# A change to a kernel

A Trainium2 kernel in raw Bass. Each change is traced through the code before it is run; then its result is given, and at the end why.

## The inputs

The reference program's inputs, by name, type and shape:

~~~text
L0_attn_x: float32 [16, 1024, 256]
L0_attn_q_w: float32 [256, 256]
L0_attn_q_b: float32 [256]
L0_attn_k_w: float32 [256, 256]
L0_attn_k_b: float32 [256]
L0_attn_v_w: float32 [256, 256]
L0_attn_v_b: float32 [256]
L0_attn_o_w: float32 [256, 256]
L0_attn_o_b: float32 [256]
L0_ffn_w_gate: float32 [704, 256]
L0_ffn_w_up: float32 [704, 256]
L0_ffn_w_down: float32 [256, 704]
L0_c: float32 [16, 256]
L0_wmod: float32 [256, 1536]
~~~

## The kernel

This version passes the check below. Parts that the changes do not touch are left out, as marked.

~~~python
import itertools
import math
from contextlib import ExitStack
import concourse.bass as bass
from concourse import mybir
ALU = mybir.AluOpType
ACT = mybir.ActivationFunctionType
AX = mybir.AxisListType
F32 = mybir.dt.float32
BF16 = mybir.dt.bfloat16
I32 = mybir.dt.int32
U32 = mybir.dt.uint32
P = 128
BANK = 512
B, S, D = 16, 1024, 256
H, HD = 16, 16
G = 4
NG = H // G
T = S // P
C = D // P
FF = 704
FH = FF // 2
GU = 2 * FF // P
FC = -(-FF // P)
BLOCK = 16
EPS = 1e-5
SPLIT = 6 * HD
KS = SPLIT + 6
KT = KS + 3
Q_PARTS = (0, 0, 0, 1, 1, 2)
K_PARTS = (0, 1, 2, 0, 1, 0)
VW = HD + 1
# ... lines 33 to 37 left out
PART_SLOT = (0, 1, 2, 0)
P_SLOTS = 3
NPAIR = T // 2
STEPS = [(kt, c) for c in range(2) for kt in range((c + 1) * T // 2)]
NS = len(STEPS)
# ... lines 43 to 63 left out
        self.bank, self.before, self.holder = {}, {}, {}
    def add(self, engine, event, cost, due, *after, lag=0.06, ring=None, takes=None, lock=None, banks=0, holder=None):
        self.jobs[engine, event] = (cost, due, [a for a in after if a], lag, ring, takes, lock, banks)
        if banks:
            self.holder[event] = holder or (self.RINGS[ring][1], event)
    def settle(self):
        jobs, done, free = self.jobs, {}, {e: 0.0 for e in self.order}
# ... lines 71 to 147 left out
        self.done = done
        self.rings = filled
        return self
def plan():
    p = Plan()
    L = 240.0
    def pe(event, cost, due, *after, ring, on, takes_cost, then=(), lock=None, banks=1):
# ... lines 155 to 169 stand in the diff
        last = None
        for u in range(4):
# ... lines 172 to 187 left out
    def maxima(b, at):
        n, last = 0, ("PE", ("S", b - 1, NG - 1, NT - 1))
        for g in range(NG):
            for j, (qt, _, heads) in enumerate(TILES):
# ... lines 192 to 198 stand in the diff
                n += heads * w
            old = ("MT", b, g - 1) if g else ("MT", b - 1, NG - 1)
# ... lines 201 to 226 left out
            normalise(b, g, due)
    def normalise(b, g, due):
# ... lines 229 to 247 stand in the diff
        for r in range(NPAIR):
            pe(("O", b, r), 1.75, at + 2.0 + r, ("POOL", ("MUL", b, 0)), ("POOL", ("MUL", b, 1)), ("POOL", ("WG", b)),
# ... lines 250 to 252 left out
        for r in range(NPAIR):
# ... lines 254 to 260 stand in the diff
            p.add("POOL", ("XQ", b, r), 2.6, due + 6, ("DVE", ("XQ", b, r)), takes="Q")
            pe(("XT", b, r), 0.55, due + 8, ("POOL", ("XQ", b, r)), ("PE", ("UP", *tile(2 * r - 3))),
               ring="A", on="ACT", takes_cost=0.59)
            for t in (2 * r, 2 * r + 1):
# ... lines 265 to 272 left out
                p.add("DVE", ("HR", b, t), 1.75, late + 4, ("DVE", ("UP", b, t)), ("DVE", ("HQ", *tile(t - 1))))
                p.add("DVE", ("HQ", b, t), 3.15, late + 6, ("DVE", ("HR", b, t)), ring="Q")
                p.add("POOL", ("HQ", b, t), 3.4, late + 8, ("DVE", ("HQ", b, t)), takes="Q")
                for k in range(2):
                    pe(("HT", b, t, k), 0.55 if k == 0 else 0.3, late + 12, ("POOL", ("HQ", b, t)),
                       ("PE", ("HT", b, t, 0)) if k else None, ("PE", ("DN", *tile(t - 2))), ring="A", on="ACT",
                       takes_cost=0.59 if k == 0 else 0.38)
                pe(("DN", b, t), 2.75, late + 14, ("ACT", ("HT", b, t, 1)), ("PE", ("DN", *tile(t - 1))), ring="D", on="DVE",
# ... lines 281 to 286 stand in the diff
        attention(b, b * L)
# ... lines 288 to 297 stand in the diff
    start_slope = 2.0 ** (-8.0 / H)
# ... lines 299 to 301 left out
    with ExitStack() as ctx:
        def sb(name, shape, dt=F32):
            return ctx.enter_context(nc.sbuf_tensor(name, shape, dt))
        def sem(name):
            return ctx.enter_context(nc.semaphore(name))
        banks = ctx.enter_context(nc.psum_tensor("banks", [P, Plan.BANKS * BANK], F32))
        qa = [sb(f"qa{g}", [P, G, S], BF16) for g in range(NG)]
        ka = [sb(f"ka{g}", [P, G, S], BF16) for g in range(NG)]
        arena = sb("arena", [P, P_SLOTS * G * BANK])
# ... lines 311 to 313 left out
        xa = sb("xa", [P, T, D])
# ... lines 315 to 317 left out
        featT = sb("featT", [P, C, S])
# ... lines 319 to 332 left out
        wqT, wkT, wvT, woT, wog = (sb(n, [P, C, D]) for n in ("wqT", "wkT", "wvT", "woT", "wog"))
        wguT = sb("wguT", [P, C, 2 * FF])
        wdT = sb("wdT", [P, FC, D])
        bqc, bkc = sb("bqc", [P, C]), sb("bkc", [P, C])
        bv_row, bo_row = sb("bv_row", [P, D]), sb("bo_row", [P, D])
        modc = sb("modc", [P, 2 * C, B])
        mask = sb("mask", [P, S], BF16)
        maskT = sb("maskT", [P, P], BF16)
        ident, identb = sb("ident", [P, P]), sb("identb", [P, P], BF16)
        stats = sb("stats", [P, T, 6])
        mv, rs = ([sb(f"{n}{k}", shape) for k in range(2)] for n, shape in (("mv", [P, T, 2]), ("rs", [P, T])))
# ... lines 344 to 347 left out
        topT = [sb(f"topT{n}", [3 * G * T, P], BF16) for n in range(2)]
# ... lines 349 to 356 stand in the diff
        csT = arena[:, D:D + C * B].rearrange("p (c n) -> p c n", c=C)
        mod = arena[0:B, 2 * D:8 * D].rearrange("p (a f) -> p a f", a=6)
        gate_abs = arena[0:B, 8 * D:9 * D]
        slope_row = xb[0][0:1, 0:8 * H].rearrange("p (a n) -> p a n", a=8)
# ... lines 361 to 368 stand in the diff
        o_free = sem("o_free")
        sums_in, rsums_ready, rsums_out, rsumT_in = sem("sums_in"), sem("rsums_ready"), sem("rsums_out"), sem("rsumT_in")
        outputs_in, normal = sem("outputs_in"), sem("normal")
        va_ready = sem("va_ready")
        x_in, ga_in, ffn_rows_in = sem("x_in"), sem("ga_in"), sem("ffn_rows_in")
        xr_in = [sem(f"xr_in{r}") for r in range(NPAIR)]
        stored = [sem(f"stored{r}") for r in range(NPAIR)]
        xn_ready = sem("xn_ready")
# ... lines 377 to 384 left out
        w_in = [sem(f"w_in{n}") for n in range(5)]
        pool_set, mask_set, ident_set, tiny_set, slope_in, cs_ready = (
# ... lines 387 to 393 stand in the diff
        def bank(event):
            first, number = PLAN.bank[event]
            return banks[:, first * BANK:(first + number) * BANK]
        in_a, in_d, in_q = NUMBER["A"], NUMBER["D"], NUMBER["Q"]
        block = ctx.enter_context(nc.Block())
        @block.sync
        def _(sp):
            sp.dma_start(c_sb[:, :], cond).then_inc(w_in[0], 16)
# ... lines 402 to 431 stand in the diff
                kind, b = e[0], e[1]
# ... lines 433 to 440 left out
                elif kind == "XIN":
                    r = e[2]
# ... lines 443 to 449 stand in the diff
                    sp.wait_ge(x2_done, b * T + 2 * r + 2)
# ... lines 451 to 454 left out
                elif kind == "MOVE":
# ... lines 456 to 463 left out
                    for r, part in enumerate(order):
                        sp.dma_start(dst[r * HD:(r + 1) * HD, :, :], src[half:half + 64, part, :]).then_inc(part_in[u, g], 16)
                elif kind == "TOP":
# ... lines 467 to 472 stand in the diff
                    sp.wait_ge(o_free, 2 * n + 2)
                    if kind == "DEN":
                        if n:
                            sp.wait_ge(rsums_ready, n)
                        sp.dma_start(sums[:, :], oT[HD:P:P // G, :]).then_inc(sums_in, 16)
# ... lines 478 to 483 stand in the diff
                                         oT[P // G * h:P // G * h + HD, :]).then_inc(outputs_in, 16)
# ... lines 485 to 504 left out
        def _(pe):
            def open_setup(e):
                if e in SETUP_A and SETUP_A.index(e) >= 2:
                    pe.wait_ge(a_free, SETUP_A.index(e) - 1)
                if e in SETUP_D and SETUP_D.index(e) >= 2:
                    pe.wait_ge(d_free, SETUP_D.index(e) - 1)
                return setup_bank(e)
            def open_banks(e, a=(), d=()):
                for sem, number, setup, read in ((a_free, in_a, SETUP_A, a), (d_free, in_d, SETUP_D, d)):
                    before = [number.get(o, 0) if o else len(setup) for o in PLAN.before[e]]
                    done = max(before + [number[r] for r in read])
                    if done:
                        pe.wait_ge(sem, done)
                copied = [(o[1] * NG + o[2]) * 2 + o[3] + 1 for o in PLAN.before[e] if o and o[0] == "CO"]
                if copied:
# ... lines 520 to 570 stand in the diff
                    if kind == "T":
# ... lines 572 to 604 left out
                    elif kind == "S":
# ... lines 606 to 608 left out
                        ps = open_banks(e)
# ... lines 610 to 615 stand in the diff
                                      start=True, stop=False, skip_group_check=True)
# ... lines 617 to 639 left out
                    elif kind == "U":
# ... lines 641 to 644 left out
                        for c in range(C):
# ... lines 646 to 653 stand in the diff
                                mm = pe.matmul(ps[:, t * D:(t + 1) * D], featT[:, c, (4 * half + t) * P:(4 * half + t + 1) * P],
# ... lines 655 to 668 left out
                    elif kind == "XT":
# ... lines 670 to 677 left out
                        mm.then_inc(a_full, 1)
                    elif kind in ("GA", "UP"):
# ... lines 680 to 686 stand in the diff
                            mm.then_inc(a_full, 1)
# ... lines 688 to 695 left out
                    elif kind == "HT":
# ... lines 697 to 699 left out
                        for j in range(4 if k == 0 else FC - 4):
                            mm = pe.transpose(ps[:, j * P:(j + 1) * P], hid[t % 2][:, (4 * k + j) * P:(4 * k + j + 1) * P],
                                              ident[:, :])
# ... lines 703 to 749 stand in the diff
                    if kind == "CO":
# ... lines 751 to 753 left out
                        if n:
                            act.wait_ge(outputs_in, 64 * n)
# ... lines 756 to 761 stand in the diff
                        _, _, g, s, j = e
                        _, w = span(s)
# ... lines 764 to 769 stand in the diff
                        nc.scalar.activation(probs[:, s % P_SLOTS, j * heads:(j + 1) * heads, 0:w],
                                             ps[:, 0:heads * w].rearrange("p (h q) -> p h q", h=heads), ACT.Exp).then_inc(a_free, 1)
# ... lines 772 to 776 left out
                    elif kind == "U":
# ... lines 778 to 781 left out
                        act.wait_ge(a_full, full)
# ... lines 783 to 788 stand in the diff
                    elif kind == "GA":
# ... lines 790 to 792 left out
                    elif kind == "HT":
                        _, _, t, k = e
                        nch = 4 if k == 0 else FC - 4
                        act.wait_ge(a_full, full)
                        nc.scalar.copy(hqT[t % 2][:, 4 * k:4 * k + nch, :],
# ... lines 798 to 806 stand in the diff
        def _(pool):
            nc.gpsimd.memset(ident[:, :], 0.0).then_inc(mask_set, 1)
# ... lines 809 to 812 left out
            for m in (ident, identb):
                nc.gpsimd.affine_select(out=m[:, :], in_=m[:, :], compare_op=ALU.not_equal, fill=1.0, base=0,
                                        pattern=[[-1, P]], channel_multiplier=1).then_inc(ident_set, 1)
            nc.gpsimd.affine_select(out=mask[:, S - P:S], in_=mask[:, S - P:S], compare_op=ALU.is_ge, fill=MASKED, base=0,
# ... lines 817 to 835 stand in the diff
                    for g in (0, 1):
# ... lines 837 to 850 left out
            def run():
                for e in PLAN.order["POOL"]:
# ... lines 853 to 855 left out
                    elif kind == "OB":
# ... lines 857 to 862 stand in the diff
                            pool.wait_ge(d_full, in_d["O", b - 1, NPAIR - 1])
# ... lines 864 to 895 left out
        def _(dve):
            steps = itertools.count(1)
            def step(ins):
                ins.then_inc(vector_step, 1)
                dve.wait_ge(vector_step, next(steps))
            def rsqrt(k):
                var, y = mv[k][:, :, 1], rs[k][:, :]
                v, a = ve[:, :], tn[:, :]
                step(nc.vector.tensor_scalar(v, var, EPS, None, ALU.add))
                step(nc.vector.tensor_scalar(y.bitcast(I32), v.bitcast(I32), -0.5, RSQRT_GUESS, ALU.mult, ALU.add))
                for _ in range(3):
                    step(nc.vector.tensor_tensor(a, y, y, ALU.mult))
                    step(nc.vector.scalar_tensor_tensor(out=a, in0=a, scalar=-0.5, in1=v, op0=ALU.mult, op1=ALU.mult))
                    step(nc.vector.scalar_tensor_tensor(out=y, in0=a, scalar=1.5, in1=y, op0=ALU.add, op1=ALU.mult))
            def moments(k, src, t0, n):
                for t in range(t0, t0 + n):
                    ins = nc.vector.bn_stats(stats[:, t, :], src[:, t, :])
                step(ins)
# ... lines 914 to 919 stand in the diff
                step(nc.vector.tensor_reduce(am, blocks(src), AX.X, ALU.max, apply_absolute_value=True))
# ... lines 921 to 929 left out
            def quantise(tile, n):
                nb = n // BLOCK
                m, am, sc, iv = tm[0][:, 0:n], amax["H"][:, 0:nb], scales["H"][0][:, 0:nb], inv["H"][:, 0:nb]
                block_scales(tile, am, sc, iv)
                step(round_to_grid(tile, iv, m))
                step(nc.vector.tensor_tensor(tile, tile, m, ALU.subtract))
                return nc.vector.tensor_tensor(blocks(tile), blocks(tile), spread(sc), ALU.mult)
            def run():
                for e in PLAN.order["DVE"]:
# ... lines 939 to 977 left out
                    elif kind == "N1":
                        dve.wait_ge(x_in, b * 16 + 16)
                        moments(0, xa, 4 * e[2], 4)
# ... lines 981 to 994 stand in the diff
                            ins = nc.vector.tensor_tensor(va[:, t + j, :, 0:HD], ps[:, j, :, :],
# ... lines 996 to 1063 left out
            nc.vector.memset(slope_row[:, 6, 0:6:2], 1.0)
            step(nc.vector.memset(slope_row[:, 7, 1:6:2], 1.0))
# ... lines 1066 to 1084 stand in the diff
                step(nc.vector.tensor_scalar(gate_abs, gate_abs, 0.25, None, ALU.max))
                step(nc.vector.tensor_scalar(mod[:, k, :], mod[:, k, :], 0.0, 2.0, ALU.is_ge, ALU.mult))
# ... lines 1087 to 1110 stand in the diff
    return float(np.float32(v))
def bf16(v):
# ... lines 1113 to 1143 left out
~~~

## The check

Each version is built for the chip and then run in the instruction-level simulator with its race detector on. The run must end, and the outputs must be finite and agree with the reference within bounds. A version can fail by a data race, a semaphore race, a deadlock, NaN or inf, wrong values, a read of memory that it has not written, or a refusal by the build. The simulator fills memory that was never written with NaN and refuses most reads of bytes that still belong to an earlier tile.

## Change 1, to the kernel above

~~~diff
--- before.py
+++ after.py
@@ -155,15 +155,14 @@
         p.add("PE", event, cost, due, *after, lag=0.22, ring=ring, lock=lock, banks=banks)
         p.add(on, event, takes_cost, due, ("PE", event), *then, takes=ring)
     def projections(b, at):
-        early = b == 0
         if b:
             p.add("SP", ("XA", b), 0.7, at, ("POOL", ("SPL", b - 1, 3)), lag=7.0)
-        for h in range(2):
-            p.add("DVE", ("N1", b, h), 2.4, at + 0.05 * L, ("SP", ("XA", b)) if b else None,
-                  ("DVE", ("N3", b - 1, 1)) if b else None, ("DVE", ("N1", b, 0)) if h else None)
-        p.add("DVE", ("N2", b), 2.2, at + 0.06 * L, ("DVE", ("N1", b, 1)))
-        for h in range(2):
-            p.add("DVE", ("N3", b, h), 1.75, at + 0.07 * L + h, ("DVE", ("N2", b)), ("DVE", ("N3", b, 0)) if h else None)
+            for h in range(2):
+                p.add("DVE", ("N1", b, h), 2.4, at + 0.05 * L, ("SP", ("XA", b)), ("DVE", ("N3", b - 1, 1)),
+                      ("DVE", ("N1", b, 0)) if h else None)
+            p.add("DVE", ("N2", b), 2.2, at + 0.06 * L, ("DVE", ("N1", b, 1)))
+            for h in range(2):
+                p.add("DVE", ("N3", b, h), 1.75, at + 0.07 * L + h, ("DVE", ("N2", b)), ("DVE", ("N3", b, 0)) if h else None)
         for c in range(C):
             for hf in range(2):
                 pe(("TR", b, c, hf), 0.5, at + 0.08 * L + c, ("DVE", ("N3", b, 1)), ("PE", ("V", b - 1, 1)), ring="A", on="ACT", takes_cost=0.8)
@@ -192,7 +191,8 @@
                 w = (qt + 1) * P
                 due = at + L * n / (NG * sum(h * (q + 1) * P for q, _, h in TILES)) - 30.0
                 pe(("S", b, g, j), 0.65 if qt == 0 else heads * (cols(w) + 0.11) if w <= BANK else cols(BANK) + cols(w - BANK), due, last,
-                   *((("SP", ("MOVE", b, u, g)) for u in (2 * (g // 2), 2 * (g // 2) + 1)) if j == 0 else ()),
+                   *([("SP", ("MOVE", b, u, g)) for u in (2 * (g // 2), 2 * (g // 2) + 1)]
+                     + [("DVE", ("QROW", b, g)), ("ACT", ("KROW", b, g))] if j == 0 else ()),
                    ring="D", on="DVE", takes_cost=(0.2 if w <= BANK else 0.33) + 1.042e-3 * w * heads, banks=-(-heads * tile_pitch(heads, w) // BANK),
                    then=(("DVE", ("SM", b, g - 1) if g else ("SM", b - 1, NG - 1)),) if j == 0 else ())
                 last = ("PE", ("S", b, g, j))
@@ -229,19 +229,32 @@
         old = (b, g - 1) if g else (b - 1, NG - 1)
         done = [("ACT", ("CO", b, g, c)) for c in range(2)]
         p.add("SP", ("DEN", b, g), 0.7, due, *done, ("DVE", ("RD", *old)), lag=4.0)
-        p.add("SP", ("NUM", b, g), 2.6, due + 1, *done, ("PE", ("O", b - 1, NPAIR - 1)), lag=7.0)
+        p.add("SP", ("NUM", b, g), 2.6, due + 1, *done, ("PE", ("O", b - 1, NPAIR - 1)), ("PE", ("WT", 0, GU // 2)), lag=7.0)
         p.add("DVE", ("RD", b, g), 0.4, due, ("SP", ("DEN", b, g)), ("SP", ("RDW", *old)))
         p.add("SP", ("RDW", b, g), 0.7, due, ("DVE", ("RD", b, g)), ("SP", ("RBC", *old)), lag=6.0)
         p.add("SP", ("RBC", b, g), 0.7, due, ("SP", ("RDW", b, g)), ("POOL", ("MUL", b, g // 2 - 1) if g >= 2 else ("MUL", b - 1, C - 1)), lag=7.0)
         if g % 2:
             p.add("POOL", ("MUL", b, g // 2), 2.4, due + 10.0, *((("SP", (k, b, n)) for n in (g - 1, g) for k in ("NUM", "RBC"))))
+    def weights():
+        for n in range(GU // 2 + 1):
+            p.add("DVE", ("WQ", 0, n), 5.1, 60.0 + 16.0 * n, ("DVE", ("WQ", 0, n - 1)), ring=None)
+            pe(("WT", 0, n), 1.1, 66.0 + 16.0 * n, ("DVE", ("WQ", 0, n)), ("PE", ("WT", 0, n - 1)), ring="A", on="ACT", takes_cost=0.6)
+        p.add("SP", ("DOWN", 0), 0.7, 120.0, ("PE", ("WT", 0, 3)), ("DVE", ("WQ", 0, GU // 2)), lag=5.0)
+        for m in range(C):
+            p.add("DVE", ("WQ", 0, GU // 2 + 1 + m), 6.3, 160.0 + 16.0 * m, ("SP", ("DOWN", 0)), ("DVE", ("WQ", 0, GU // 2 + m)))
+            for k in range(2):
+                pe(("WD", 0, m, k), 0.8, 166.0 + 16.0 * m, ("DVE", ("WQ", 0, GU // 2 + 1 + m)), ("PE", ("WD", 0, m, 0)) if k else ("PE", ("WD", 0, m - 1, 1)),
+                   ring="A", on="ACT", takes_cost=0.6)
+        for g in range(NG):
+            p.add("DVE", ("QROW", 0, g), 2.8, -30.0 + 20.0 * g, ("DVE", ("QROW", 0, g - 1)))
+            p.add("ACT", ("KROW", 0, g), 3.6, -30.0 + 20.0 * g, ("ACT", ("KROW", 0, g - 1)))
     def residual(b, at):
         p.add("SP", ("GROW", b), 0.7, at, ("POOL", ("WG", b - 1)), lag=3.0)
         p.add("POOL", ("OB", b), 0.75, at + 10.0, ("SP", ("GROW", b)), ("POOL", ("FOLD", b - 1, NPAIR - 1)))
         p.add("POOL", ("WG", b), 1.3, at + 12.0, ("POOL", ("OB", b)), ("PE", ("O", b - 1, NPAIR - 1)))
         p.add("SP", ("FROW", b), 0.7, at + L, ("POOL", ("RES", b - 1, T - 1)), lag=3.0)
         for r in range(NPAIR):
-            p.add("SP", ("XIN", b, r), 0.7, at + L * (r + 2) / NPAIR, ("SP", ("OUT", b - 1, r)), lag=3.0)
+            p.add("SP", ("XIN", b, r), 0.7, at + L * (r + 2) / NPAIR, ("SP", ("OUT", b - 1, r)) if b else ("PE", ("WD", 0, C - 1, 1)), lag=3.0)
             p.add("POOL", ("FOLD", b, r), 1.3, at + L * (r + 2) / NPAIR, ("SP", ("XIN", b, r)), ("POOL", ("OB", b)),
                   ("POOL", ("FOLD", b, r - 1)) if r else None)
     def feed_forward(b, at):
@@ -254,7 +267,7 @@
             due = first + r * every
             pair = lambda n: (b, r + n) if r + n >= 0 else (b - 1, r + n + NPAIR)
             tile = lambda t: (b, t) if t >= 0 else (b - 1, t + T)
-            p.add("DVE", ("LN", b, r), 2.6, due, ("DVE", ("LR", b)), ("SP", ("FROW", b)), ("PE", ("XT", *pair(-2))),
+            p.add("DVE", ("LN", b, r), 2.6, due, ("DVE", ("LR", b)), ("ACT", ("WT", 0, GU // 2)), ("ACT", ("WD", 0, C - 1, 1)), ("SP", ("FROW", b)), ("PE", ("XT", *pair(-2))),
                   ("DVE", ("HQ", *tile(2 * r - 3))))
             p.add("DVE", ("XR", b, r), 1.35, due + 2, ("DVE", ("LN", b, r)), ("DVE", ("XQ", *pair(-1))))
             p.add("DVE", ("XQ", b, r), 2.75, due + 4, ("DVE", ("XR", b, r)), ring="Q")
@@ -281,6 +294,7 @@
                    takes_cost=0.47, then=(("POOL", ("RES", *tile(t - 2))),))
                 p.add("POOL", ("RES", b, t), 0.8, late + 16, ("DVE", ("DN", b, t)), ("POOL", ("RES", *tile(t - 1))))
             p.add("SP", ("OUT", b, r), 0.7, due + every, ("POOL", ("RES", b, 2 * r + 1)), lag=3.5)
+    weights()
     for b in range(B):
         projections(b, (b - 1) * L)
         maxima(b, b * L - L / NG)
@@ -288,10 +302,8 @@
         residual(b, b * L)
         feed_forward(b, (b + 1) * L)
     return p.settle()
-SETUP = ([("CT",)] + [("MM", n) for n in range(3)] + [("MC",)]
-         + [("WT", n) for n in range(-(-GU // 2))] + [("WD", m, k) for m in range(C) for k in range(2)])
-SETUP_A = [e for e in SETUP if e[0] in ("CT", "MC", "WT", "WD")]
-SETUP_D = [e for e in SETUP if e[0] == "MM"]
+SETUP_A = [("CT",), ("MC",)]
+SETUP_D = [("MM", n) for n in range(3)]
 PLAN = plan()
 NUMBER = {r: {e: n for n, e in enumerate(setup + PLAN.rings[r], 1)} for r, setup in (("A", SETUP_A), ("D", SETUP_D), ("Q", []))}
 def adaln_block(nc, x, wq, bq, wk, bk, wv, bv, wo, bo, w_gu, w_down, cond, w_mod, out):
@@ -349,8 +361,8 @@
         amax, inv = ({k: sb(n + k, [P, w // BLOCK]) for k, w in (("X", 2 * D), ("H", FF))} for n in ("amax", "inv"))
         scales = {k: [sb(f"scale{k}{n}", [P, w // BLOCK]) for n in range(2)] for k, w in (("X", 2 * D), ("H", FF))}
         tiniest = sb("tiniest", [P, FF // BLOCK])
-        w_mod_sb = qa[0][:, 0:3, :].rearrange("p a n -> p (a n)").bitcast(F32)
-        w_mod_sb2 = qa[1][:, 0:3, :].rearrange("p a n -> p (a n)").bitcast(F32)
+        w_mod_sb = wguT[:, :, :].rearrange("p c n -> p (c n)")[:, 0:6 * D]
+        w_mod_sb2 = wdT[:, :, :].rearrange("p c n -> p (c n)")
         wraw = xr[:, :, :].rearrange("p t f -> p (t f)")
         wraw2 = onT[:, :, :].rearrange("p c q -> p (c q)")
         c_sb = arena[0:B, 0:D]
@@ -361,8 +373,8 @@
         slope_col = xb[1][:, 0:H]
         is_a, is_b = (xb[1][:, H + n:H + n + 1] for n in range(2))
         pos_a = oT[:, :]
-        pos_b = featT[:, 0, :]
-        ones = featT[:, 1, :]
+        pos_b = arena[:, 10 * D:14 * D]
+        ones = arena[:, 14 * D:18 * D]
         a_full, a_free = sem("a_full"), sem("a_free")
         d_full, d_free = sem("d_full"), sem("d_free")
         pv_done = sem("pv_done")
@@ -387,7 +399,7 @@
             sem(n) for n in ("pool_set", "mask_set", "ident_set", "tiny_set", "slope_in", "cs_ready"))
         banks_clear, pad_clear, rows_out = sem("banks_clear"), sem("pad_clear"), sem("rows_out")
         ones_set, pos_ready, key_rows = sem("ones_set"), sem("pos_ready"), sem("key_rows")
-        mod_ready, static_rows, wq_ready = (sem(n) for n in ("mod_ready", "static_rows", "wq_ready"))
+        norm_ready, mod_ready, static_rows, wq_ready = (sem(n) for n in ("norm_ready", "mod_ready", "static_rows", "wq_ready"))
         def setup_bank(event):
             n = SETUP_A.index(event) % 2 if event in SETUP_A else 2 + SETUP_D.index(event) % 2
             return banks[:, n * BANK:(n + 1) * BANK]
@@ -402,30 +414,26 @@
             sp.dma_start(w_mod_sb, w_mod[0:P, :]).then_inc(w_in[0], 16)
             sp.dma_start(w_mod_sb2, w_mod[P:2 * P, :]).then_inc(w_in[0], 16)
             sp.dma_start(xa[:, :, :], x[0].rearrange("(t p) f -> p t f", p=P)).then_inc(x_in, 16)
+            for dst, src in ((wqT, wq), (wkT, wk)):
+                sp.dma_start(dst[:, :, :], src.rearrange("(c p) n -> p c n", p=P)).then_inc(w_in[2], 16)
+            for dst, src in ((bqc, bq), (bkc, bk)):
+                sp.dma_start(dst[:, :], src).then_inc(w_in[2], 16)
+            sp.wait_ge(tiny_set, 1)
+            sp.dma_start(slope_col[SPLIT:KS, :], slope_row[0:1, 0:6, :]).then_inc(slope_in, 16)
+            sp.dma_start(is_a[SPLIT:KS, :], slope_row[0:1, 6, 0:6]).then_inc(slope_in, 16)
+            sp.dma_start(is_b[SPLIT:KS, :], slope_row[0:1, 7, 0:6]).then_inc(slope_in, 16)
+            for dst, src in ((wvT, wv), (woT, wo)):
+                sp.dma_start(dst[:, :, :], src.rearrange("(c p) n -> p c n", p=P)).then_inc(w_in[4], 16)
+            for dst, src in ((bv_row, bv), (bo_row, bo)):
+                sp.dma_start(dst[:, :], src.broadcast_to((P, D))).then_inc(w_in[4], 16)
             sp.dma_start(wraw[:, 0:8 * D].rearrange("p (n k) -> p n k", k=D),
                          w_gu[0:8 * P, :].rearrange("(n p) k -> p n k", p=P)).then_inc(w_in[1], 16)
             sp.dma_start(wraw2[:, 0:3 * D].rearrange("p (n k) -> p n k", k=D),
                          w_gu[8 * P:GU * P, :].rearrange("(n p) k -> p n k", p=P)).then_inc(w_in[1], 16)
-            for dst, src in ((wqT, wq), (wkT, wk), (wvT, wv), (woT, wo)):
-                sp.dma_start(dst[:, :, :], src.rearrange("(c p) n -> p c n", p=P)).then_inc(w_in[2], 16)
-            for dst, src in ((bqc, bq), (bkc, bk)):
-                sp.dma_start(dst[:, :], src).then_inc(w_in[2], 16)
-            for dst, src in ((bv_row, bv), (bo_row, bo)):
-                sp.dma_start(dst[:, :], src.broadcast_to((P, D))).then_inc(w_in[2], 16)
-            sp.wait_ge(tiny_set, 1)
-            sp.dma_start(slope_col[SPLIT:KS, :], slope_row[0:1, 0:6, :]).then_inc(slope_in, 16)
-            sp.dma_start(is_a[SPLIT:KS, :], slope_row[0:1, 6, 0:6]).then_inc(slope_in, 16)
-            sp.dma_start(is_b[SPLIT:KS, :], slope_row[0:1, 7, 0:6]).then_inc(slope_in, 16)
             sp.wait_ge(mod_ready, 1)
             for n, src in enumerate((2, 4, 3, 5)):
                 sp.dma_start(rows_dram[:, n * D:(n + 1) * D], mod[:, src, :]).then_inc(rows_out, 16)
-            sp.wait_ge(wq_ready, 6)
-            sp.wait_ge(a_full, in_a["WT", 3])
-            sp.dma_start(wraw[:, 0:2 * FF].rearrange("p (m k) -> p m k", m=C),
-                         w_down.rearrange("(m p) k -> p m k", p=P)).then_inc(w_in[3], 16)
             sp.wait_ge(rows_out, 64)
-            sp.wait_ge(static_rows, H)
-            sp.wait_ge(key_rows, NG)
             def batch_tiles(a, b, r):
                 return a[b].rearrange("(t p) f -> p t f", p=P)[:, 2 * r:2 * r + 2, :]
             for e in PLAN.order["SP"]:
@@ -443,7 +451,7 @@
                     if b:
                         sp.wait_ge(stored[r], b * 16)
                     else:
-                        sp.wait_ge(a_full, in_a["WD", C - 1, 1])
+                        sp.wait_ge(a_full, in_a["WD", 0, C - 1, 1])
                     sp.dma_start(xr[:, 2 * r:2 * r + 2, :], batch_tiles(x, b, r)).then_inc(xr_in[r], 16)
                 elif kind == "OUT":
                     r = e[2]
@@ -467,6 +475,11 @@
                     g = e[2]
                     sp.wait_ge(d_free, in_d["MT", b, g])
                     sp.dma_start(qa[g][KS:KT, :, :], topT[g % 2][:, :]).then_inc(top_in[g], 16)
+                elif kind == "DOWN":
+                    sp.wait_ge(wq_ready, GU // 2 + 1)
+                    sp.wait_ge(a_full, in_a["WT", 0, 3])
+                    sp.dma_start(wraw[:, 0:2 * FF].rearrange("p (m k) -> p m k", m=C),
+                                 w_down.rearrange("(m p) k -> p m k", p=P)).then_inc(w_in[3], 16)
                 elif kind in ("DEN", "NUM"):
                     g = e[2]
                     n = b * NG + g
@@ -478,6 +491,8 @@
                     else:
                         if b:
                             sp.wait_ge(d_full, in_d["O", b - 1, NPAIR - 1])
+                        else:
+                            sp.wait_ge(a_full, in_a["WT", 0, GU // 2])
                         half = 64 * (g % 2)
                         for h in range(G):
                             sp.dma_start(onT[half + HD * h:half + HD * (h + 1), g // 2, :],
@@ -520,51 +535,26 @@
                     pe.wait_ge(o_free, max(copied))
                 return bank(e)
             def setup():
-                for e in SETUP:
-                    kind = e[0]
-                    if kind == "CT":
-                        ps = open_setup(e)
-                        pe.wait_ge(banks_clear, 1)
-                        pe.wait_ge(ident_set, 4)
-                        pe.wait_ge(cs_ready, 1)
-                        for c in range(C):
-                            mm = pe.transpose(ps[:, c * B:(c + 1) * B], c_sb[:, c * P:(c + 1) * P], ident[0:B, 0:B])
-                        mm.then_inc(a_full, 1)
-                    elif kind == "MM":
-                        ps = open_setup(e)
-                        pe.wait_ge(w_in[0], 48)
-                        pe.wait_ge(a_free, in_a["CT",])
-                        for c, w in enumerate((w_mod_sb, w_mod_sb2)):
-                            mm = pe.matmul(ps[0:B, 0:BANK], csT[:, c, :], w[:, e[1] * BANK:(e[1] + 1) * BANK],
-                                           start=(c == 0), stop=(c == C - 1))
-                        mm.then_inc(d_full, 1)
-                    elif kind == "MC":
-                        ps = open_setup(e)
-                        pe.wait_ge(mod_ready, 1)
-                        for k in range(2 * C):
-                            src = mod[:, 1 - k // C, (k % C) * P:(k % C + 1) * P]
-                            mm = pe.transpose(ps[:, k * B:(k + 1) * B], src, ident[0:B, 0:B])
-                        mm.then_inc(a_full, 1)
-                    elif kind == "WT":
-                        ps = open_setup(e)
-                        pe.wait_ge(wq_ready, e[1] + 1)
-                        tiles = 2 if 2 * e[1] + 1 < GU else 1
-                        for c in range(C):
-                            for j in range(tiles):
-                                t = 2 * e[1] + j
-                                src = wraw[:, t * D:(t + 1) * D] if t < 8 else wraw2[:, (t - 8) * D:(t - 7) * D]
-                                mm = pe.transpose(ps[:, (c * tiles + j) * P:(c * tiles + j + 1) * P],
-                                                  src[:, c * P:(c + 1) * P], ident[:, :])
-                        mm.then_inc(a_full, 1)
-                    elif kind == "WD":
-                        _, m, k = e
-                        ps = open_setup(e)
-                        pe.wait_ge(wq_ready, 7 + m)
-                        for j in range(4 if k == 0 else FC - 4):
-                            a = m * FF + (4 * k + j) * P
-                            z = min(a + P, (m + 1) * FF)
-                            mm = pe.transpose(ps[0:z - a, j * P:(j + 1) * P], wraw[:, a:z], ident[:, :])
-                        mm.then_inc(a_full, 1)
+                ps = open_setup(("CT",))
+                pe.wait_ge(banks_clear, 1)
+                pe.wait_ge(ident_set, 4)
+                pe.wait_ge(cs_ready, 1)
+                for c in range(C):
+                    mm = pe.transpose(ps[:, c * B:(c + 1) * B], c_sb[:, c * P:(c + 1) * P], ident[0:B, 0:B])
+                mm.then_inc(a_full, 1)
+                pe.wait_ge(w_in[0], 48)
+                pe.wait_ge(a_free, in_a["CT",])
+                for n in range(3):
+                    ps = open_setup(("MM", n))
+                    for c, w in enumerate((w_mod_sb, w_mod_sb2)):
+                        mm = pe.matmul(ps[0:B, 0:BANK], csT[:, c, :], w[:, n * BANK:(n + 1) * BANK], start=(c == 0), stop=(c == C - 1))
+                    mm.then_inc(d_full, 1)
+                ps = open_setup(("MC",))
+                pe.wait_ge(norm_ready, 1)
+                for k in range(2 * C):
+                    src = mod[:, 1 - k // C, (k % C) * P:(k % C + 1) * P]
+                    mm = pe.transpose(ps[:, k * B:(k + 1) * B], src, ident[0:B, 0:B])
+                mm.then_inc(a_full, 1)
             def run():
                 for e in PLAN.order["PE"]:
                     kind, b = e[0], e[1]
@@ -610,6 +600,9 @@
                         if j == 0:
                             for u in (2 * (g // 2), 2 * (g // 2) + 1):
                                 pe.wait_ge(part_in[u, g], b * 96 + 96)
+                            if b == 0:
+                                pe.wait_ge(static_rows, G * g + G)
+                                pe.wait_ge(key_rows, g + 1)
                         triangle = mask[:, S - P:S]
                         if qt == 0:
                             pe.matmul(ps[:, :], identb[:, :], triangle.unsqueeze(1).broadcast_to((P, G, P)),
@@ -646,8 +639,31 @@
                             mm = pe.matmul(ps[:, :], w[:, c, m * P:(m + 1) * P], featT[:, c, hf * BANK:(hf + 1) * BANK],
                                            start=(c == 0), stop=(c == C - 1))
                         mm.then_inc(a_full, 1)
+                    elif kind == "WT":
+                        n = e[2]
+                        ps = open_banks(e)
+                        pe.wait_ge(wq_ready, n + 1)
+                        tiles = 2 if 2 * n + 1 < GU else 1
+                        for c in range(C):
+                            for j in range(tiles):
+                                a = 2 * n + j
+                                src = wraw[:, a * D:(a + 1) * D] if a < 8 else wraw2[:, (a - 8) * D:(a - 7) * D]
+                                mm = pe.transpose(ps[:, (c * tiles + j) * P:(c * tiles + j + 1) * P],
+                                                  src[:, c * P:(c + 1) * P], ident[:, :])
+                        mm.then_inc(a_full, 1)
+                    elif kind == "WD":
+                        _, _, m, k = e
+                        ps = open_banks(e)
+                        pe.wait_ge(wq_ready, GU // 2 + 2 + m)
+                        for j in range(4 if k == 0 else FC - 4):
+                            a = m * FF + (4 * k + j) * P
+                            z = min(a + P, (m + 1) * FF)
+                            mm = pe.transpose(ps[0:z - a, j * P:(j + 1) * P], wraw[:, a:z], ident[:, :])
+                        mm.then_inc(a_full, 1)
                     elif kind == "V":
                         half = e[2]
+                        if b == 0:
+                            pe.wait_ge(w_in[4], 16 * 4)
                         ps = open_banks(e, a=[("TR", b, c, half) for c in range(C)])
                         for t in range(4):
                             for c in range(C):
@@ -680,7 +696,7 @@
                         t = e[2]
                         src = xqT[(t // 2) % 2][:, :, (t % 2) * P:(t % 2 + 1) * P]
                         if kind == "GA":
-                            ps = open_banks(e, a=[("XT", b, t // 2)])
+                            ps = open_banks(e, a=[("XT", b, t // 2), ("WT", 0, GU // 2)])
                             for c in range(C):
                                 mm = pe.matmul(ps[:, 0:FH], src[:, c, :], wguT[:, c, e[3] * FH:(e[3] + 1) * FH],
                                                start=(c == 0), stop=(c == C - 1))
@@ -703,47 +719,24 @@
                         mm.then_inc(a_full, 1)
                     elif kind == "DN":
                         t = e[2]
-                        ps = open_banks(e, a=[("HT", b, t, 1)])
+                        ps = open_banks(e, a=[("HT", b, t, 1), ("WD", 0, C - 1, 1)])
                         for c in range(FC):
                             mm = pe.matmul(ps[:, 0:D], hqT[t % 2][:, c, :], wdT[:, c, :], start=(c == 0), stop=(c == FC - 1))
                         mm.then_inc(d_full, 1)
-            pe.wait_ge(w_in[2], 16 * 8)
             setup()
+            pe.wait_ge(w_in[2], 16 * 4)
             run()
         @block.scalar
         def _(act):
             def setup():
-                for e in SETUP_A:
-                    kind = e[0]
-                    ps = setup_bank(e)
-                    full = in_a[e]
-                    if kind == "CT":
-                        act.wait_ge(a_full, full)
-                        nc.scalar.copy(csT[:, :, :], ps[:, 0:C * B].rearrange("p (c n) -> p c n", c=C)).then_inc(a_free, 1)
-                    elif kind == "MC":
-                        for g in range(NG):
-                            act.wait_ge(pos_ready, 1)
-                            act.wait_ge(ones_set, g + 1)
-                            nc.scalar.copy(ka[g][SPLIT:KS, :, :],
-                                           pos_a[SPLIT:KS, :].unsqueeze(1).broadcast_to((6, G, S))).then_inc(key_rows, 1)
-                        act.wait_ge(a_full, full)
-                        nc.scalar.copy(modc[:, :, :], ps[:, 0:2 * C * B].rearrange("p (c n) -> p c n", n=B)).then_inc(a_free, 1)
-                        act.wait_ge(a_free, full)
-                    elif kind == "WT":
-                        tiles = 2 if 2 * e[1] + 1 < GU else 1
-                        act.wait_ge(a_full, full)
-                        nc.scalar.copy(wguT[:, :, 2 * e[1] * P:(2 * e[1] + tiles) * P],
-                                       ps[:, 0:C * tiles * P].rearrange("p (c n) -> p c n", c=C)).then_inc(a_free, 1)
-                    elif kind == "WD":
-                        _, m, k = e
-                        act.wait_ge(a_full, full)
-                        if k == 0:
-                            nc.scalar.copy(wdT[:, 0:4, m * P:(m + 1) * P],
-                                           ps[:, 0:4 * P].rearrange("p (c n) -> p c n", n=P)).then_inc(a_free, 1)
-                        else:
-                            act.wait_ge(pool_set, 1)
-                            nc.scalar.copy(wdT[:, 4, m * P:(m + 1) * P], ps[:, 0:P])
-                            nc.scalar.copy(wdT[0:FF % P, 5, m * P:(m + 1) * P], ps[0:FF % P, P:2 * P]).then_inc(a_free, 1)
+                act.wait_ge(a_full, in_a["CT",])
+                nc.scalar.copy(csT[:, :, :], setup_bank(("CT",))[:, 0:C * B].rearrange("p (c n) -> p c n", c=C)).then_inc(a_free, 1)
+                act.wait_ge(a_full, in_a["MC",])
+                nc.scalar.copy(modc[:, :, :], setup_bank(("MC",))[:, 0:2 * C * B].rearrange("p (c n) -> p c n", n=B)).then_inc(a_free, 1)
+                act.wait_ge(a_free, in_a["MC",])
+                act.wait_ge(w_in[2], 16 * 4)
+                nc.scalar.mul(bqc[:, :], bqc[:, :], 1.0 / math.sqrt(HD)).then_inc(cs_ready, 1)
+                act.wait_ge(cs_ready, 2)
             def run():
                 for e in PLAN.order["ACT"]:
                     kind, b = e[0], e[1]
@@ -756,6 +749,13 @@
                             act.wait_ge(sums_in, 16 * n)
                         nc.scalar.copy(oT[:, c * BANK:(c + 1) * BANK], bank(("PV", b, g, FIRST[c]))).then_inc(o_free, 1)
                         continue
+                    if kind == "KROW":
+                        g = e[2]
+                        act.wait_ge(pos_ready, 1)
+                        act.wait_ge(ones_set, g + 1)
+                        nc.scalar.copy(ka[g][SPLIT:KS, :, :],
+                                       pos_a[SPLIT:KS, :].unsqueeze(1).broadcast_to((6, G, S))).then_inc(key_rows, 1)
+                        continue
                     ps = bank(e)
                     full = in_a[e]
                     if kind == "T":
@@ -764,6 +764,7 @@
                         heads = together(s)
                         if (b, g, s, j) == (0, 0, 0, 0):
                             act.wait_ge(rows_out, 64)
+                            act.wait_ge(static_rows, H)
                         if j == 0 and (b * NG + g) * NS + s >= P_SLOTS:
                             act.wait_ge(pv_done, (b * NG + g) * NS + (s - P_SLOTS + 1))
                         act.wait_ge(a_full, full)
@@ -783,6 +784,22 @@
                         bias, factor = (bqc, 1.0 / math.sqrt(HD)) if name == "q" else (bkc, 1.0)
                         nc.scalar.activation(qk[u % 2][:, hf * BANK:(hf + 1) * BANK], ps[:, :], ACT.Identity,
                                              bias=bias[:, m:m + 1], scale=factor).then_inc(a_free, 1)
+                    elif kind == "WT":
+                        n = e[2]
+                        tiles = 2 if 2 * n + 1 < GU else 1
+                        act.wait_ge(a_full, full)
+                        nc.scalar.copy(wguT[:, :, 2 * n * P:(2 * n + tiles) * P],
+                                       ps[:, 0:C * tiles * P].rearrange("p (c n) -> p c n", c=C)).then_inc(a_free, 1)
+                    elif kind == "WD":
+                        _, _, m, k = e
+                        act.wait_ge(a_full, full)
+                        if k == 0:
+                            nc.scalar.copy(wdT[:, 0:4, m * P:(m + 1) * P],
+                                           ps[:, 0:4 * P].rearrange("p (c n) -> p c n", n=P)).then_inc(a_free, 1)
+                        else:
+                            act.wait_ge(pad_clear, 3)
+                            nc.scalar.copy(wdT[:, 4, m * P:(m + 1) * P], ps[:, 0:P])
+                            nc.scalar.copy(wdT[0:FF % P, 5, m * P:(m + 1) * P], ps[0:FF % P, P:2 * P]).then_inc(a_free, 1)
                     elif kind == "XT":
                         act.wait_ge(a_full, full)
                         nc.scalar.copy(xqT[e[2] % 2][:, :, :], ps[:, :].rearrange("p (c n) -> p c n", c=C)).then_inc(a_free, 1)
@@ -798,9 +815,6 @@
                                        ps[:, 0:nch * P].rearrange("p (c n) -> p c n", n=P)).then_inc(a_free, 1)
             act.wait_ge(w_in[0], 48)
             nc.scalar.activation(c_sb[:, :], c_sb[:, :], ACT.Silu).then_inc(cs_ready, 1)
-            act.wait_ge(w_in[2], 16 * 8)
-            nc.scalar.mul(bqc[:, :], bqc[:, :], 1.0 / math.sqrt(HD)).then_inc(cs_ready, 1)
-            act.wait_ge(cs_ready, 2)
             setup()
             run()
         @block.gpsimd
@@ -817,19 +831,23 @@
                                     pattern=[[-1, P]], channel_multiplier=1).then_inc(ident_set, 1)
             nc.gpsimd.affine_select(out=maskT[:, :], in_=maskT[:, :], compare_op=ALU.is_ge, fill=MASKED, base=0,
                                     pattern=[[1, P]], channel_multiplier=-1).then_inc(ident_set, 1)
-            nc.gpsimd.memset(wdT[:, FC - 1, :], 0.0).then_inc(pool_set, 1)
             for n, (dst, base, pattern) in enumerate(((pos_a, -S // 2, [[P, T], [0, P]]), (pos_b, 0, [[0, T], [1, P]]))):
-                pool.wait_ge(pool_set, n + 1)
+                if n:
+                    pool.wait_ge(pool_set, n)
+                else:
+                    pool.wait_ge(ident_set, 4)
                 nc.gpsimd.iota(dst[SPLIT:KS, :].rearrange("p (t n) -> p t n", t=T), pattern=pattern, base=base,
                                channel_multiplier=0, allow_small_or_imprecise_dtypes=True).then_inc(pool_set, 1)
+            pool.wait_ge(pool_set, 2)
+            nc.gpsimd.memset(ones[SPLIT:KS, :], 1.0).then_inc(pool_set, 1)
             pool.wait_ge(pool_set, 3)
-            nc.gpsimd.memset(ones[SPLIT:KS, :], 1.0).then_inc(pool_set, 1)
-            pool.wait_ge(pool_set, 4)
             for g in range(NG):
                 nc.gpsimd.memset(ka[g][SPLIT:KT, :, :], 1.0).then_inc(ones_set, 1)
                 pool.wait_ge(ones_set, g + 1)
             for m in range(2):
                 nc.gpsimd.memset(hid[m][:, FF:FC * P], 0.0).then_inc(pad_clear, 1)
+            pool.wait_ge(d_full, in_d["MM", 2])
+            nc.gpsimd.memset(wdT[:, FC - 1, :], 0.0).then_inc(pad_clear, 1)
             def split(b, u):
                 dst = parts[PART_SLOT[u]]
                 if u == 3:
@@ -857,6 +875,8 @@
                         pool.wait_ge(ga_in, b * 16 + 16)
                         if b:
                             pool.wait_ge(folded, b * NPAIR)
+                        else:
+                            pool.wait_ge(w_in[4], 16 * 4)
                         nc.gpsimd.tensor_tensor(obg[:, :], bo_row[:, :], ga_row[:, :], ALU.mult).then_inc(obg_ready, 1)
                     elif kind == "WG":
                         if b:
@@ -914,6 +934,11 @@
                 for t in range(t0, t0 + n):
                     ins = nc.vector.bn_aggr(mv[k][:, t, :], stats[:, t, :])
                 step(ins)
+            def normal_rows(tiles):
+                for t in tiles:
+                    ins = nc.vector.tensor_scalar(xa[:, t, :], xa[:, t, :], mv[0][:, t, 0:1], rs[0][:, t:t + 1],
+                                                  ALU.subtract, ALU.mult)
+                ins.then_inc(xn_ready, 1)
             blocks = lambda ap: ap.rearrange("p (n k) -> p n k", k=BLOCK)
             spread = lambda ap: ap.unsqueeze(2).broadcast_to((P, ap.shape[-1], BLOCK))
             def block_scales(src, am, sc, iv):
@@ -981,14 +1006,30 @@
                     elif kind == "N2":
                         rsqrt(0)
                     elif kind == "N3":
-                        for t in range(4 * e[2], 4 * e[2] + 4):
-                            ins = nc.vector.tensor_scalar(xa[:, t, :], xa[:, t, :], mv[0][:, t, 0:1], rs[0][:, t:t + 1],
-                                                          ALU.subtract, ALU.mult)
-                        ins.then_inc(xn_ready, 1)
+                        normal_rows(range(4 * e[2], 4 * e[2] + 4))
+                    elif kind == "QROW":
+                        g = e[2]
+                        for i in range(G):
+                            nc.vector.tensor_scalar(qa[g][SPLIT:KS, i, :], ones[SPLIT:KS, :],
+                                                    slope_col[SPLIT:KS, g * G + i:g * G + i + 1], None, ALU.mult).then_inc(static_rows, 1)
+                    elif kind == "WQ":
+                        n = e[2]
+                        if n <= GU // 2:
+                            dve.wait_ge(w_in[1], 32)
+                            w = 2 * D if 2 * n + 1 < GU else D
+                            tile = wraw[:, 2 * n * D:2 * n * D + w] if n < 4 else wraw2[:, (2 * n - 8) * D:(2 * n - 8) * D + w]
+                        else:
+                            dve.wait_ge(w_in[3], 16)
+                            m, w = n - GU // 2 - 1, FF
+                            tile = wraw[:, m * FF:(m + 1) * FF]
+                        quantise(tile, w).then_inc(wq_ready, 1)
+                        dve.wait_ge(wq_ready, n + 1)
                     elif kind == "V":
                         t = 4 * e[2]
                         if b:
                             dve.wait_ge(pv_done, b * NG * NS)
+                        else:
+                            dve.wait_ge(w_in[4], 16 * 4)
                         dve.wait_ge(d_full, in_d[e])
                         ps = bank(e).rearrange("p (t h w) -> p t h w", t=4, h=H)
                         for j in range(4):
@@ -1066,19 +1107,28 @@
             dve.sem_inc(tiny_set, 1)
             nc.vector.memset(va[:, :, :, HD:VW], 1.0)
             nc.vector.memset(tiniest[:, :], 1e-12)
-            dve.wait_ge(pool_set, 4)
+            def mod_copy(n):
+                e = ("MM", n)
+                dve.wait_ge(d_full, in_d[e])
+                nc.vector.tensor_copy(mod[:, 2 * n:2 * n + 2, :],
+                                      setup_bank(e)[0:B, :].rearrange("p (a f) -> p a f", a=2)).then_inc(d_free, 1)
+            dve.wait_ge(x_in, 16)
+            moments(0, xa, 0, T)
+            rsqrt(0)
+            mod_copy(0)
+            dve.wait_ge(d_free, in_d["MM", 0])
+            nc.vector.tensor_scalar(mod[:, 1, :], mod[:, 1, :], 1.0, None, ALU.add).then_inc(norm_ready, 1)
+            for half in range(2):
+                normal_rows(range(4 * half, 4 * half + 4))
+            dve.wait_ge(pool_set, 3)
             dve.wait_ge(slope_in, 48)
             step(nc.vector.tensor_scalar(pos_b[SPLIT:KS, :], pos_b[SPLIT:KS, :], is_b[SPLIT:KS, :], None, ALU.mult))
             nc.vector.scalar_tensor_tensor(out=pos_a[SPLIT:KS, :], in0=pos_a[SPLIT:KS, :], scalar=is_a[SPLIT:KS, :],
                                            in1=pos_b[SPLIT:KS, :], op0=ALU.mult, op1=ALU.add).then_inc(pos_ready, 1)
-            for n in range(3):
-                e = ("MM", n)
-                dve.wait_ge(d_full, in_d[e])
-                nc.vector.tensor_copy(mod[:, 2 * n:2 * n + 2, :],
-                                      setup_bank(e)[0:B, :].rearrange("p (a f) -> p a f", a=2)).then_inc(d_free, 1)
+            for n in (1, 2):
+                mod_copy(n)
             dve.wait_ge(d_free, in_d["MM", 2])
-            for k in (1, 4):
-                step(nc.vector.tensor_scalar(mod[:, k, :], mod[:, k, :], 1.0, None, ALU.add))
+            step(nc.vector.tensor_scalar(mod[:, 4, :], mod[:, 4, :], 1.0, None, ALU.add))
             for k in (2, 5):
                 step(nc.vector.scalar_tensor_tensor(out=gate_abs, in0=mod[:, k, :], scalar=-1.0, in1=mod[:, k, :],
                                                     op0=ALU.mult, op1=ALU.max))
@@ -1087,24 +1137,7 @@
                 step(nc.vector.scalar_tensor_tensor(out=mod[:, k, :], in0=mod[:, k, :], scalar=-1.0, in1=gate_abs,
                                                     op0=ALU.add, op1=ALU.mult))
             dve.sem_inc(mod_ready, 1)
-            for g in range(NG):
-                for i in range(G):
-                    nc.vector.tensor_scalar(qa[g][SPLIT:KS, i, :], ones[SPLIT:KS, :],
-                                            slope_col[SPLIT:KS, g * G + i:g * G + i + 1], None, ALU.mult).then_inc(static_rows, 1)
-            dve.wait_ge(static_rows, H)
-            dve.wait_ge(key_rows, NG)
-            dve.wait_ge(w_in[1], 32)
-            for n in range(-(-GU // 2)):
-                w = 2 * D if 2 * n + 1 < GU else D
-                tile = wraw[:, 2 * n * D:2 * n * D + w] if n < 4 else wraw2[:, (2 * n - 8) * D:(2 * n - 8) * D + w]
-                quantise(tile, w).then_inc(wq_ready, 1)
-                dve.wait_ge(wq_ready, n + 1)
-            dve.wait_ge(w_in[3], 16)
-            for m in range(C):
-                tile = wraw[:, m * FF:(m + 1) * FF]
-                quantise(tile, FF).then_inc(wq_ready, 1)
-                dve.wait_ge(wq_ready, 7 + m)
-            dve.wait_ge(w_in[2], 16 * 8)
+            dve.wait_ge(pos_ready, 1)
             run()
 def f32(v):
     import numpy as np
~~~

### Trace

1. The diff, hunk by hunk.
- Plan `projections`: N1/N2/N3 only for b>0; batch 0 moves to DVE setup.
- `maxima`: S at j==0 follows QROW, KROW.
- NUM follows WT(0,5); new `weights()` adds WQ, WT, DOWN, WD, QROW, KROW; XIN(0) follows WD; LN follows ACT WT/WD.
- SETUP_A shrinks to CT, MC.
- `w_mod_sb`, `w_mod_sb2` move into `wguT`, `wdT`; `pos_b`, `ones` move into `arena`; new `norm_ready`.
- SP: loads split over `w_in[2]`, `w_in[4]`; waits on `static_rows`, `key_rows` removed; DOWN event; NUM wait.
- PE, ACT: setup shortened; WT, WD, KROW in `run`; `bqc` scaling moved.
- POOL: `pool_set` renumbered; `wdT` pad memset moved, counted on `pad_clear`.
- DVE: batch-0 norm in setup; QROW, WQ in `run`; final waits replaced by `pos_ready`.

2. Shapes. GU=11, GU//2=5, FC=6. `wguT` flattened holds 2816 columns, 1536 are used; `wdT` flattened holds 6·256=1536, matching 6·D. `arena` holds 3·4·512=6144 columns; `pos_b` is 2560:3584, `ones` 3584:4608, above `gate_abs` ending at 2304. Both are 1024 wide, equal to S. All fit.

3. Semaphore counts. `w_in[2]` gets wqT, wkT, bqc, bkc: 64, and both waiters use `16 * 4`. `w_in[4]` gets four DMAs, 64, likewise. `w_in[0]` 48, `w_in[1]` 32, `slope_in` 48: full counts. `pool_set`: iota 1, iota 2, `ones` memset 3; DVE waits 3. `pad_clear`: two `hid` memsets, then `wdT`, 3. `wq_ready`: WQ n gives n+1; WT n waits 1..6; DOWN waits 6; WD m waits 7+m, produced by WQ n=6,7. `cs_ready`: Silu gives 1; the `bqc` mul gives 2 only after MC, which follows PE's `wait_ge(cs_ready, 1)`, so value 1 means the Silu.

4. Setup banks. in_a CT=1, MC=2; in_d MM0..2=1..3. Banks: CT 0, MC 1, MM 2, 3, 2. MM2 waits `d_free >= 1`, given by `mod_copy(0)`. MC waits `norm_ready`, from the add on `mod[:, 1, :]`, and reads `mod[:, 1]` and `mod[:, 0]`; the add waits `d_free >= 1`, so both rows are written. DVE reads banks 3 and 2 while ACT reads bank 1: no shared bank. No cycle: `mod_copy(0)` needs only MM0 and `x_in`.

5. Who overwrites the staged `w_mod` in `wguT` and `wdT`? ACT WT waits `a_full` from a PE instruction behind the MM matmuls; the Trainium skill, "TensorE: Matmul & The Clock Gate", states that matmuls complete in program order, so the MM reads are over. POOL's memset of `wdT[:, 5, :]`, columns 1280:1536, waits `d_full >= in_d["MM", 2]`. ACT's write of `wdT[0:64, 5, ...]` waits `pad_clear >= 3`. GA and DN wait `a_free` for WT(0,5) and WD(0,1,1). Each link has a line.

6. `wraw` and `wraw2`. DOWN overwrites `wraw[:, 0:1408]`, read by WT 0..2 (tiles 0..5, columns 0:1536) and covered by `a_full >= in_a["WT", 0, 3]`. NUM of batch 0 writes `onT`, which is `wraw2`, after `a_full >= in_a["WT", 0, 5]`, the last reader. XIN(0) writes `xr` after WD(0,1,1). Closed.

7. `arena` reuse. `probs` is defined in left-out lines 311 to 313; its size P_SLOTS·G·BANK matches `arena`. The first Exp now waits `static_rows >= H`, so all 16 QROW reads of `ones` are done, and `pos_b` was read earlier on DVE before `pos_ready`. QROW's plan predecessors are only on DVE, so this wait can likely be met.

8. `slope_col` is `xb[1][:, 0:H]`, read by QROW, now due at −30, −10, 10, 30. Before the change the final `dve.wait_ge(static_rows, H)` put these reads ahead of all of DVE's `run`. The writers of `xb[1]` lie in left-out lines, so this stays open.

9. `qa`/`ka` rows. MOVE writes rows r·16 for six parts, 0:96; QROW and KROW write 96:102. Disjoint. S waits `static_rows >= 4g+4` and `key_rows >= g+1`: 4/1 for g=0, 16/4 for g=3. TOP writes `qa[g][102:105]`, disjoint too. The rows 102:105 of `ka[g]` come from POOL's memset, reached through `ones_set` in KROW.

10. `pos_a = oT[:, :]` is unchanged by the diff, yet its reader moved. KROW g reads `pos_a[96:102, :]`, that is `oT[96:102, 0:1024]`, on ACT inside `run`. The CO branch, also on ACT, writes `oT[:, c * BANK:(c + 1) * BANK]` on all 128 partitions: the same bytes. Is the CO write ordered after the four KROW reads?

11. Old order: the KROW copies stood in ACT's setup before the `modc` copy, followed by `act.wait_ge(a_free, full)`, and SP and DVE waited `key_rows >= NG`. Those two `key_rows` waits are removed, and KROW no longer precedes ACT's setup wait. The printed waits of CO are `outputs_in >= 64 * n` and `sums_in >= 16 * n` under `if n`; for n=0 neither applies, and lines 751 to 753 are left out. No ACT line waits on `key_rows`; the only new waiter is PE in S.

12. Queue position. KROW 0..3 are due at −30, −10, 10, 30. CO(0,0,0) ends only chunk 0 of group 0; attention for group 0 ends roughly L/NG=60 after time 0. `maxima(0, -60)` gives S dues from −90: group g starts near −90+60g, and the S chain through `last` needs KROW g. `settle` is left out, so the position of KROW 3 against CO(0,0,0) is not printed. If KROW 3 came later, it would read attention output as positions. More probably all four come earlier, since ACT has them ready from the start.

13. Correction to step 11: an order can also pass through another engine. PE's S(0,g,0) waits `key_rows >= g+1`, and CO needs PV of its group, behind S(0,0,·) on PE. That covers KROW 0. KROW 3 is covered only if S(0,3,0), due near 90, precedes PV(0,0) on PE; by the dues it does not. The remaining route is ACT itself: KROW 3, then an Exp incrementing `a_free`, then PE's PV, then CO's wait for PV. The Trainium skill, "PSUM — Partial Sum Buffer", states that ScalarE's queue is strict FIFO and that engine-attached increments fire on completion. CO reads a PV bank whose last matmul consumes the Exp of the final step of chunk 0. Any KROW queued before that Exp is thereby ordered ahead of the `oT` write. KROW 3 most likely falls in front, since ACT has it ready from the start.

14. Batch-0 norm. `normal_rows` follows `rsqrt(0)`, whose last `step` completes `rs[0]`; `xn_ready` still counts two. The plan's TR still names N3(0,1), a job no longer added; other edges such as ("PE", ("V", -1, 1)) name missing jobs as well, and their handling sits in left-out `settle`. WQ uses `tm[0]` and the "H" scales and ends with `dve.wait_ge(wq_ready, n + 1)`; LN is planned after the last WD, so HQ cannot interleave. POOL's use of `tm[0]` is left out. `tiniest` is written many stepped instructions earlier.

15. Weighing. No printed line gives a certain fault. Possible ones are all data races depending on plan order: `oT` against KROW (steps 10 to 13), then `xb[1]` against QROW, then `tm[0]`. The riskiest new access is KROW's read of `pos_a` in `oT`; it is closed by `pe.wait_ge(key_rows, g + 1)` for group 0 and by the Exp-to-PV chain for later groups. The forecast is a pass, with a data race as the main alternative.

Verdict before the run: it passes the check (chance of passing: 57 in 100).

### Result

The version passed the check. It also gave the right result on a Trainium2 chip.

## Why change 1 passed

A near version failed with a data race:

~~~text
RaceCondition: Serialization hazard (Pool instruction with Q7 core 6 writing SBUF partitions 96-111 then Pool instruction with Q7 core 0 writing SBUF partitions 96-111): the earlier instruction is Pool instruction #13 and engine Pool is only synchronized with Pool instructions through #8 when the current instruction issues; two Q7 cores both reading, or both writing, the same 16 SBUF partitions at the same time can corrupt data and hang the Pool engine (seen on trn2 hardware). Make the Pool engine wait for the earlier instruction's completion before it issues the current one.
Earlier instruction:
[cut]
~~~

From that version to this one:

~~~diff
--- before.py
+++ after.py
@@ -835,4 +835,6 @@
                 if n:
                     pool.wait_ge(pool_set, n)
+                else:
+                    pool.wait_ge(ident_set, 4)
                 nc.gpsimd.iota(dst[SPLIT:KS, :].rearrange("p (t n) -> p t n", t=T), pattern=pattern, base=base,
                                channel_multiplier=0, allow_small_or_imprecise_dtypes=True).then_inc(pool_set, 1)
~~~

The fragile place is POOL's setup. The change removed `nc.gpsimd.memset(wdT[:, FC - 1, :], 0.0).then_inc(pool_set, 1)` from ahead of the iota loop. In the passing kernel before the change, that memset and `pool.wait_ge(pool_set, n + 1)` kept the first iota from issuing straight behind the `affine_select` calls. With `pool_set` renumbered, n=0 has no count to wait for, and `pool.wait_ge(ident_set, 4)` takes that place: two selects on `ident` and `identb`, one on `mask`, one on `maskT`, 4 increments.

The near version lacks that wait. Its message names two Pool instructions writing partitions 96-111, one on core 6 and one on core 0, the earlier being #13, with Pool synchronized only through #8. The later one is likely the iota into `pos_a[SPLIT:KS, :]`, partitions 96 to 101; the earlier is likely an `affine_select` over all 128 partitions.

The deciding rule comes from the message: two Q7 cores may not both write the same 16 partitions unsynchronized, even in different tensors. The Trainium skill, "GPSIMD Engine Reference", states that consecutive Pool instructions are no barrier between cores. The near version on a chip: not run.

The trace in hindsight. The pass was forecast without examining the place that decided it. Step 3 counted `pool_set` as "iota 1, iota 2, `ones` memset 3" but never asked what orders the first iota behind the `affine_select` calls once the `wdT` memset left; `pool.wait_ge(ident_set, 4)` appears in no step. Step 15 named KROW's read of `oT` as the riskiest access instead. Steps 7, 8, 12, 13 and 14 rested on left-out lines or on estimated dues. The run with the race detector on settles the doubts over `oT` against KROW, `xb[1]` against QROW, `tm[0]`, and edges to missing jobs for this plan order.

To carry over. When a change removes or moves a Pool instruction whose increment fed a later Pool wait, check that the next Pool instruction that starts at another partition, such as an iota on 96 to 101, still stands behind a wait or an explicit drain that covers the earlier full-width Pool writes, even when the tensors differ.
